# A change to a kernel

A Trainium2 kernel in raw Bass. Each change is traced through the code before it is run; then its result is given, and at the end why.

## The inputs

The reference program's inputs, by name, type and shape:

~~~text
L0_attn_x: float32 [4, 2048, 256]
L0_attn_W_in: float32 [256, 264]
L0_attn_b_in: float32 [264]
L0_attn_W_g: float32 [264, 8]
L0_attn_b_g: float32 [8]
L0_attn_W_out: float32 [264, 256]
L0_attn_b_out: float32 [256]
L0_ffn_wg: float32 [32, 256]
L0_ffn_w1: float32 [32, 256, 256]
L0_ffn_w2: float32 [32, 256, 256]
L0_ffn_w3: float32 [32, 256, 256]
L0_ffn_sw1: float32 [256, 256]
L0_ffn_sw2: float32 [256, 256]
L0_ffn_sw3: float32 [256, 256]
~~~

## The kernel

This version passes the check below. Parts that the changes do not touch are left out, as marked.

~~~python
import concourse.bass as bass
from concourse import mybir
from contextlib import ExitStack
F32 = mybir.dt.float32
F32R = mybir.dt.float32r
BF16 = mybir.dt.bfloat16
I32 = mybir.dt.int32
U32 = mybir.dt.uint32
ALU = mybir.AluOpType
ACT = mybir.ActivationFunctionType
X = mybir.AxisListType.X
P = 128
D = 256
KD = D // P
B, S = 4, 2048
N = B * S
TILES = N // P
GT = 4
GN = GT * P
GROUPS = N // GN
SD = 8
E = 32
# ... lines 23 to 25 left out
CAP = int(1.25 * N * K / E)
PAIR = 2 * P
PAIRS = CAP // PAIR - 1
STRIDE = CAP + PAIR
LOGIT_ROW = 64
GATE_COLS = LOGIT_ROW + E
NORM_CHUNKS = ((0,), (1,), (2, 3), (4, 5, 6, 7), (8, 9, 10, 11), (12, 13, 14, 15))
ROW = D + 1 + E
# ... lines 34 to 38 left out
SLOTS = 4
POOL_ADDS = range(13, CHUNKS - 1, 2)
A_PAIRS = N // PAIR
EPS_LN = 1e-5
EPS_W = 1e-9
# ... lines 44 to 49 stand in the diff
    ctx = ExitStack()
    with ctx:
        def sb(name, shape, dt=F32):
            return ctx.enter_context(nc.sbuf_tensor(name, shape, dt))
# ... lines 54 to 63 left out
        w_hl = [sb(f"w_hl{n}", [P, 6, KD, D], F32R) for n in range(2)]
        raw = sb("raw", [P, 3, KD * D])
        rows = [sb(f"rows{n}", [P, GT, ROW]) for n in range(SLOTS)]
# ... lines 67 to 71 left out
        yw = sb("yw", [P, 2, D])
        ident = sb("ident", [P, P])
        before = sb("before", [P, P], BF16)
        ones = sb("ones", [P, P], BF16)
# ... lines 76 to 88 left out
        ex = sb("ex", [P, GT, E])
# ... lines 90 to 99 left out
        sel_sum = sb("sel_sum", [P, GT])
        dest_top = sb("dest_top", [P, GT, 8])
        dest_idx = [sb(f"dest_idx{n}", [P, GT, K], U32) for n in range(SLOTS)]
        seen_new = sb("seen_new", [P, E])
# ... lines 104 to 110 stand in the diff
            wch = sb_first("wch", [P, KD, D])
            wcl = sb_first("wcl", [P, KD, D])
            wgh = sb_first("wgh", [P, KD, GATE_COLS])
            wgl = sb_first("wgl", [P, KD, GATE_COLS])
# ... lines 115 to 138 stand in the diff
        def carve(parts, n):
            at[0] += n
            return scratch[0:parts, at[0] - n:at[0]]
        s_win = carve(P, KD * (D + SD)).rearrange("p (k c) -> p k c", k=KD)
# ... lines 143 to 154 left out
        s_norm = [carve(P, SLOTS * GT) for _ in range(3)]
        xt, pb = bank("xt"), bank("pb")
        h1, h3, yb, gb = bank("h1"), bank("h3"), bank("yb"), bank("gb")
        ls = [bank("ls0"), bank("ls1")]
        banks = [xt, pb, h1, h3, yb, gb] + ls
# ... lines 160 to 166 stand in the diff
        setup_loaded = sem("setup_loaded")
        small_loaded = sem("small_loaded")
        bias_moved = sem("bias_moved")
# ... lines 170 to 194 left out
        h3_ready = sem("h3_ready")
# ... lines 196 to 199 left out
        down_ready = sem("down_ready")
# ... lines 201 to 215 left out
        scattered = [sem(f"scattered{n}") for n in range(SLOTS)]
        cnt_ready = sem("cnt_ready")
        count_step = sem("count_step")
        counts_ready = sem("counts_ready")
        zero_ready = sem("zero_ready")
# ... lines 221 to 224 left out
        row_loaded = [sem(f"row_loaded{n}") for n in range(len(row_in))]
        meta_taken = sem("meta_taken")
        y_ready = sem("y_ready")
        added = [sem(f"added{n}") for n in range(PAIRS + 1)]
# ... lines 229 to 253 left out
        def y_buf(c):
# ... lines 255 to 258 left out
        def norm_chunk(g):
            return next(n for n, groups in enumerate(NORM_CHUNKS) if g in groups)
        def norm_cols(chunk):
            groups = NORM_CHUNKS[chunk]
            return slice(groups[0] % SLOTS * GT, (groups[-1] % SLOTS + 1) * GT)
        def norm_column(g):
            return g % SLOTS * GT
        def tile_cols(a, t):
            return a[:, :].rearrange("p (k t c) -> p k t c", k=KD, t=2)[:, :, t, :]
# ... lines 268 to 282 stand in the diff
            def __init__(self, eng, name):
                self.eng, self.pairs, self.fifths = eng, eng.alloc_register(name + "_pair"), \
                    eng.alloc_register(name + "_fifth")
                eng.reg_mov(self.pairs, 0)
                eng.reg_mov(self.fifths, 0)
                self.flags, self.flag = eng.alloc_register(name + "_flags"), eng.alloc_register(name + "_flag")
            def load_flags(self):
                low = self.eng.value_load(flags[0:1, 0:1], min_val=0, max_val=2 ** (E // 2) - 1)
                high = self.eng.value_load(flags[0:1, E // 2:E // 2 + 1], min_val=0, max_val=2 ** (E // 2) - 1)
                self.eng.reg_mov(self.flags, high)
                self.eng.reg_mul(self.flags, self.flags, 2 ** (E // 2))
                self.eng.reg_add(self.flags, self.flags, low)
            def next_flag(self):
                self.eng.reg_alu(self.flag, self.flags, 1, ALU.bitwise_and)
                self.eng.reg_alu(self.flags, self.flags, 1, ALU.logical_shift_right)
                return self.eng.snap(self.flag)
            def now(self):
                return self.eng.snap(self.pairs)
            def fifths_now(self):
                return self.eng.snap(self.fifths)
            def next(self, slot):
                self.eng.reg_add(self.pairs, self.pairs, 1)
                if slot == PAIRS:
                    self.eng.reg_add(self.fifths, self.fifths, 1)
# ... lines 307 to 312 left out
        def _(sp):
            def load_x(g):
                if g >= SLOTS:
                    sp.wait_ge(x_loaded[g % SLOTS], 16 * (g // SLOTS))
                sp.dma_start(x_all[:, GT * g:GT * g + GT, :],
                             x_flat[GN * g:GN * g + GN, :].rearrange("(t p) c -> p t c", p=P)
                             ).then_inc(x_loaded[g % SLOTS], 16)
# ... lines 320 to 322 left out
            sp.dma_start(s_wr, wg).then_inc(wr_loaded, 16)
# ... lines 324 to 329 left out
            with sp.Fori(0, A_PAIRS) as q:
                sp.wait_ge(z_ready, 2 * q + 2)
                sp.dma_start(y_dram[bass.ds(q * PAIR, PAIR), :].rearrange("(t p) c -> p t c", p=P),
                             yw[:, :, :]).then_inc(z_stored, 16)
            def load_raw(e, n):
                sp.wait_ge(wh_ready, 3 * e + 1 + n)
                sp.wait_ge(wl_ready, 3 * e + 1 + n)
                sp.dma_start(raw_view(n), (w1, w3, w2)[n][bass.ds(e, 1), :, :].rearrange("a (k p) n -> p (a k) n", p=P)
                             ).then_inc(raw_loaded[n], 16)
            zeros = sp.alloc_register("sp_zeros")
            sp.reg_mov(zeros, 0)
            def store_zeros(e):
                n = sp.value_load(n_rows[0:1, bass.ds(e, 1)], min_val=0, max_val=CAP)
                stores = sp.value_load(n_zeros[0:1, bass.ds(e, 1)], min_val=1, max_val=PAIRS)
                with sp.Fori(0, stores) as j:
                    row = nc.s_assert_within(e * STRIDE + n + j * PAIR, 0, E * STRIDE - PAIR,
                                             skip_runtime_bounds_check_because="the last store starts before the "
                                             "fifth pair, or there is one store, behind at most CAP rows")
                    sp.dma_start(slot_rows[bass.ds(row, PAIR), :].rearrange("(t p) c -> p t c", p=P),
                                 zero_rows).then_inc(zeros_stored, 16)
                    sp.reg_add(zeros, zeros, 16)
            sp.wait_ge(state_low, A_PAIRS)
            sp.wait_ge(state_high2, A_PAIRS)
# ... lines 353 to 366 stand in the diff
                    sp.reg_add(transposed, transposed, 1)
                this_taken, this_transposed, stored = sp.snap(taken), sp.snap(transposed), sp.snap(zeros)
                if zeros_too:
                    sp.wait_ge(zeros_stored, stored)
                if free:
                    sp.wait_ge(xt_ready, this_transposed)
# ... lines 373 to 380 stand in the diff
                    else:
                        load_rows(0, 0, buf)
                with sp.If(fifth > 0):
                    load_rows(e, PAIRS, PAIRS - 1)
                    next_first(PAIRS)
                with sp.If(fifth < 1):
                    next_first(PAIRS - 1)
                if ahead:
                    for n in range(3):
                        if ahead > 1:
                            load_raw(e + 2, n)
# ... lines 392 to 404 stand in the diff
            for _ in range(PAIRS):
                sp.reg_add(taken, taken, 1)
                sp.reg_add(transposed, transposed, 1)
# ... lines 408 to 419 left out
        def _(pool):
            pool.memset(ident[:, :], 0.0).then_inc(consts_ready, 1)
            pool.memset(before[:, :], 0.0).then_inc(consts_ready, 1)
            pool.memset(ones[:, :], 1.0).then_inc(consts_ready, 1)
# ... lines 424 to 434 left out
            def hold(sm, value):
                pool.wait_ge(sm, value)
                pool.sem_inc(held, 1)
            for n in range(SLOTS):
                pool.dma_start(primer[0:1, :], wg[n:n + 1, 0:1]).then_inc(scattered[n], 16)
                pool.wait_ge(scattered[n], 16)
            for g in range(GROUPS):
                slot = g % SLOTS
                hold(dispatch_ready, g + 1)
                for t in range(GT):
                    if t == 1:
                        hold(actl_ready, 2 * (2 * g + 2))
                    elif t == 2 and g < GROUPS - 1:
                        hold(h3_ready, 2 * g + 3)
                    elif t == 3 and g < GROUPS - 1:
                        hold(actl_ready, 2 * (2 * g + 3))
                    for k in range(K):
                        pool.indirect_dma_start(
                            slot_rows, bass.IndirectOffsetOnAxis(dest_idx[slot][:, t, k:k + 1], 0),
                            rows[slot][:, t, :], None, bounds_check=slot_bound, oob_is_err=False
                        ).then_inc(scattered[slot], 16)
# ... lines 456 to 461 stand in the diff
                buf = slot
                for t in range(2):
                    hold(y_ready, 2 * p + t + 3)
                    pool.indirect_dma_start(
                        y_dram, bass.IndirectOffsetOnAxis(y_idx[:, buf, t:t + 1], 0), y_out[buf][:, t, :], None,
                        bounds_check=token_bound, oob_is_err=False, compute_op=ALU.add).then_inc(added[buf], 16)
                count.next(slot)
# ... lines 469 to 484 stand in the diff
            pool.sem_inc(held, 1)
            hold(xh_ready, count.now() + (A_PAIRS + 1))
            hold(xl_ready, count.now() + (A_PAIRS + 1))
            for c in range(CHUNKS):
                pool.dma_start(y_buf(c), y_dram[tail_tokens(c), :].rearrange("(t p) c -> p t c", p=P)
                               ).then_inc(y_loaded[c], 16)
            for c in POOL_ADDS:
                pool.wait_ge(gated, c + 1)
                nc.gpsimd.tensor_tensor(s_all[:, tail_tiles(c), :], s_all[:, tail_tiles(c), :],
                                        x_all[:, tail_tiles(c), :], ALU.add).then_inc(out_ready_pool, 1)
        @block.tensor
        def _(pe):
            mm = nc.tensor.matmul
# ... lines 498 to 527 left out
            mm(ls[0][0:1, 0:D], s_one, s_bout, start=False, stop=True).then_inc(setup_pe, 1)
# ... lines 529 to 534 left out
            def up(p, wts, cols, between=None):
                pe.wait_ge(xh_ready, p + 1)
                pe.wait_ge(xl_ready, p + 1)
                for n, (dst, taken, made) in enumerate(((h1, silu_ready, h1_ready), (h3, act_ready, h3_ready))):
                    if not is_zero(p):
                        pe.wait_ge(taken, p)
                    for m in range(KD):
                        for k in range(KD):
                            out = dst[:, m * PAIR:m * PAIR + PAIR]
                            high = wts[:, 2 * n, k, m * P:m * P + P]
                            low = wts[:, 2 * n + 1, k, m * P:m * P + P]
                            mm(out, high, xh[:, k, cols], start=(k == 0), stop=False)
                            mm(out, low, xh[:, k, cols], start=False, stop=False)
                            ins = mm(out, high, xl[:, k, cols], start=False, stop=(k == KD - 1))
                    ins.then_inc(made, 1)
                    if n == 0 and between is not None:
                        between()
            def down(p, wts, taken):
# ... lines 553 to 555 left out
                for t in range(2):
                    pe.wait_ge(acth_ready, 2 * p + t + 1)
                    pe.wait_ge(actl_ready, 2 * p + t + 1)
                    for k in range(KD):
                        c = k * PAIR + t * P
                        dst = yb[:, t * D:t * D + D]
# ... lines 562 to 564 left out
                ins.then_inc(down_ready, 1)
# ... lines 566 to 577 left out
            def s_inputs(p):
                i = p % 2
                for t in range(2):
                    dst = ls[t]
# ... lines 582 to 588 left out
            def add_states(p, i):
                pe.wait_ge(state_high2, p + 1)
                pe.wait_ge(state_low, p + 1)
                for t in range(2):
                    cols = slice(i * PAIR + t * P, i * PAIR + t * P + P)
                    mm(ls[t][:, 0:D], state_hl[:, cols], wo[:, :], start=False, stop=True).then_inc(ls_ready, 1)
# ... lines 595 to 601 left out
            def gate_inputs(p):
# ... lines 603 to 609 left out
                dst = gb[0:GATE_COLS, 0:PAIR]
# ... lines 611 to 628 left out
            for p in range(A_PAIRS):
# ... lines 630 to 636 left out
                def meanwhile():
                    if has_next:
                        gate_inputs(p + 1)
                    if p > 0:
                        down(p - 1, w_hl[1], [(z_ready, 2 * p - 2)])
# ... lines 642 to 644 left out
                        positions(g)
                up(p, w_hl[1], region(i), meanwhile)
                if has_next:
# ... lines 648 to 654 stand in the diff
                pe.wait_ge(xh_ready, q + A_PAIRS)
                pe.wait_ge(xl_ready, q + A_PAIRS)
                transposes(row_in[buf])
            def down_before(q, wts):
# ... lines 659 to 680 stand in the diff
        def _(sc):
            av = nc.scalar.activation
            n_setup = [0]
# ... lines 684 to 697 left out
            def normalise(g, tiles):
                slot = g % SLOTS
                sc.wait_ge(norm_ready, norm_chunk(g) + 1)
                if g >= SLOTS:
                    sc.wait_ge(scattered[slot], g // SLOTS * SCATTERS + 16)
# ... lines 703 to 724 left out
            def split_high(wts, loads, matrices=range(3)):
                for n in matrices:
                    sc.wait_ge(raw_loaded[n], loads)
                    av(wts[:, 2 * n, :, :], raw_view(n), ACT.Copy).then_inc(wh_ready, 1)
            assert n_setup[0] == SETUP_ACT
            def exps(g):
                sc.wait_ge(centred, g + 1)
                av(ex[:, :, :], ex[:, :, :], ACT.Exp).then_inc(exp_ready, 1)
# ... lines 733 to 736 left out
            def take_logits_t(p):
# ... lines 738 to 740 left out
                av(logits_t[:, :], gb[LOGIT_ROW:GATE_COLS, 0:PAIR], ACT.Copy).then_inc(lt_ready, 1)
# ... lines 742 to 748 left out
            def xhigh(p, cols, wait=None):
                sc.wait_ge(xt_ready, p + 1)
                if wait is not None:
                    sc.wait_ge(*wait)
                av(xh[:, :, cols], xt[:, :].rearrange("p (k t) -> p k t", k=KD), ACT.Copy).then_inc(xh_ready, 1)
            def silu(p):
                sc.wait_ge(h1_ready, p + 1)
                if not is_zero(p):
                    sc.wait_ge(actl_ready, 2 * p)
                av(act[:, :], h1[:, :], ACT.Silu).then_inc(silu_ready, 1)
            def act_high(p):
                sc.wait_ge(act_ready, p + 1)
                if not is_zero(p):
                    sc.wait_ge(down_ready, p)
                for t in range(2):
                    av(tile_cols(acth, t), tile_cols(act, t), ACT.Copy).then_inc(acth_ready, 1)
            def take_z(p):
                sc.wait_ge(down_ready, p + 1)
                if not is_zero(p):
                    sc.wait_ge(z_stored, 16 * p)
                for t in range(2):
                    av(yw[:, t, :], yb[:, t * D:t * D + D], ACT.Copy).then_inc(z_ready, 1)
            def gates(p):
# ... lines 772 to 776 left out
                av(gate, gb[0:SD, 0:PAIR], ACT.Tanh, bias=gate_bias[:, :], scale=0.5).then_inc(tanh_ready, 1)
# ... lines 778 to 796 left out
            for p in range(A_PAIRS):
# ... lines 798 to 813 left out
                if g < GROUPS - 1:
# ... lines 815 to 817 left out
                act_high(p)
            take_z(A_PAIRS - 1)
            split_high(w_hl[0], 32)
# ... lines 821 to 841 stand in the diff
                if c >= len(banks):
                    sc.wait_ge(gated, c + 1 - len(banks))
                av(bank_tiles(c), y_buf(c), ACT.Silu).then_inc(silu_y, 1)
        @block.vector
        def _(ve):
# ... lines 847 to 853 left out
            for values, n in ((g_max, EG), (g_top, 8), (masked, E), (e_top, 8)):
                const(v.memset(values[:, :, n:n + 4], MARKER))
            const(v.memset(wgh[:, :, :].bitcast(F32), 0.0))
            const(v.memset(wgl[:, :, :].bitcast(F32), 0.0))
            const(v.memset(state_hl[0:96, :].bitcast(F32), 0.0))
            const(v.memset(state_hl[96:P, :].bitcast(F32), 1.0))
# ... lines 860 to 865 stand in the diff
                v.memset(pad[:, n:n + 1], 0.0)
            def statistics(g):
                ve.wait_ge(x_loaded[g % SLOTS], g // SLOTS * 16 + 16)
# ... lines 869 to 875 left out
            def variances(chunk):
                cols = norm_cols(chunk)
                ve.wait_ge(mean_ready, (NORM_CHUNKS[chunk][-1] + 1) * GT)
                v.tensor_scalar(sd[:, cols], mean_var[:, cols, 1], EPS_LN, None, ALU.add).then_inc(var_ready, 1)
            def norm_link(ins, value):
                ins.then_inc(norm_step, 1)
                ve.wait_ge(norm_step, value)
            def norm_prepare(chunk):
# ... lines 884 to 889 left out
                v.tensor_tensor(newton[:, cols], newton[:, cols], half_var[:, cols], ALU.mult).then_inc(norm_step, 1)
# ... lines 891 to 927 left out
            def split_low(wts, splits, matrices=range(3)):
                for n in matrices:
                    ve.wait_ge(wh_ready, splits + n)
                    v.tensor_tensor(wts[:, 2 * n + 1, :, :], raw_view(n), wts[:, 2 * n, :, :].bitcast(F32),
                                    ALU.subtract).then_inc(wl_ready, 1)
            def xlow(p, cols, wait=None):
                ve.wait_ge(xh_ready, p + 1)
                if wait is not None:
                    ve.wait_ge(*wait)
                v.tensor_tensor(xl[:, :, cols], xt[:, :].rearrange("p (k t) -> p k t", k=KD),
                                xh[:, :, cols].bitcast(F32), ALU.subtract).then_inc(xl_ready, 1)
            def gate_act(p):
                ve.wait_ge(h3_ready, p + 1)
                ve.wait_ge(silu_ready, p + 1)
                v.tensor_tensor(act[:, :], act[:, :], h3[:, :], ALU.mult).then_inc(act_ready, 1)
            def act_low(p):
                if not is_zero(p):
                    ve.wait_ge(down_ready, p)
                for t in range(2):
                    ve.wait_ge(acth_ready, 2 * p + t + 1)
                    v.tensor_tensor(tile_cols(actl, t), tile_cols(act, t), tile_cols(acth, t).bitcast(F32),
                                    ALU.subtract).then_inc(actl_ready, 1)
            def recurrence(p, i, starts):
# ... lines 951 to 959 left out
                before = GN - 1 if i == 0 else PAIR - 1
                v.tensor_tensor_scan(states[:, region(i)], gate, omg, 0.0 if starts else states[:, before:before + 1],
                                     ALU.mult, ALU.add).then_inc(states_ready, 1)
# ... lines 963 to 994 left out
            def mark_best(g, marked, values, best):
                settled(route_step, g * ROUTE_STEPS + step[0])
                for t in range(GT):
                    v.match_replace(marked[:, t, :], best[:, t, :].rearrange("p (a b) -> p a b", b=4)[:, 0::2, :],
                                    values[:, t, :], MARK).then_inc(route_step, 1)
# ... lines 1000 to 1014 left out
            def route_weights(g, slot):
# ... lines 1016 to 1020 left out
                v.tensor_tensor(rows[slot][:, :, WCOL:ROW], sel[:, :, :],
                                over(sel_sum[:, :].unsqueeze(2), [P, GT, E]), ALU.mult).then_inc(route_step, 1)
                step[0] += 1
            def route_place(g):
# ... lines 1025 to 1027 left out
                v.scalar_tensor_tensor(dest[:, :, :], dest[:, :, :], FAR, pos, ALU.mult, ALU.add).then_inc(pos_taken, 1)
                with nc.allow_low_precision(reason="small whole numbers"):
                    route_unlinked(g, v.reduce_sum(seen_new[:, :], chosen[:, :, :].rearrange("p t e -> p e t"), X))
                ve.wait_ge(pos_taken, g + 1)
                route_unlinked(g, v.scalar_tensor_tensor(dest[:, :, :], dest[:, :, :], 1.0, chosen[:, :, :],
                                                         ALU.add, ALU.mult))
            def route_send(g, slot):
                settled(route_step, g * ROUTE_STEPS + step[0])
                for t in range(GT):
                    v.max(dest_top[:, t, :], dest[:, t, :]).then_inc(route_step, 1)
                step[0] += GT
# ... lines 1039 to 1044 stand in the diff
            split_low(w_hl[1], 1)
            norm_prepare(1)
            norm_finish(1)
            recurrence(0, 0, True)
# ... lines 1049 to 1052 left out
            for p in range(A_PAIRS):
                g, i = divmod(p, 2)
                slot = g % SLOTS
                has_next = p < A_PAIRS - 1
# ... lines 1057 to 1072 left out
                else:
# ... lines 1074 to 1079 left out
                    gate_act(p)
                    if has_next:
                        states_low(p + 1, 1 - i)
                    act_low(p)
                    if g in (0, 1):
                        statistics(5 + 2 * g)
                    elif g in (3, 4, 7, 8):
                        statistics(g + 5)
                    elif g in (5, 9):
                        statistics(g + 6)
                    if g in (1, 5, 9):
                        variances(norm_chunk(g + 3))
                    if g in (0, 2, 6, 10):
# ... lines 1093 to 1099 stand in the diff
            ve.wait_ge(cnt_ready, 1)
            steps = [0]
            def count_link(ins):
                steps[0] += 1
                ins.then_inc(count_step, 1)
                ve.wait_ge(count_step, steps[0])
            count_link(v.tensor_scalar(counts, cnt, float(CAP), None, ALU.min))
            count_link(v.tensor_scalar(n_zeros_f, counts, float(PAIR), 1.0, ALU.is_lt, ALU.add))
            for m in range(2, PAIRS):
# ... lines 1109 to 1115 stand in the diff
            while width < E // 2:
                cols = E - 2 * width + 1
                count_link(v.scalar_tensor_tensor(flags_f[:, 0:cols], flags_f[:, width:width + cols], float(2 ** width),
                                                  flags_f[:, 0:cols], ALU.mult, ALU.add))
                width *= 2
            v.tensor_copy(flags[:, :], flags_f).then_inc(counts_ready, 1)
            split_low(w_hl[0], 4)
            count = PairCounter(ve, "dve")
            def take_meta(q, buf, fills):
                ve.wait_ge(row_loaded[buf], fills * 16)
                v.tensor_copy(meta[:, bass.ds(q % 4, 1), :, :].rearrange("p a t c -> p (a t) c"),
                              row_in[buf][:, :, TOK:ROW]).then_inc(meta_taken, 1)
            def take_y_before(q, e, buf, uses):
                ve.wait_ge(meta_taken, q)
                ve.wait_ge(down_ready, q + A_PAIRS)
                if not is_zero(uses):
                    ve.wait_ge(added[buf], uses)
                for t in range(2):
                    m = meta[:, bass.ds((q + 3) % 4, 1), t, :].rearrange("p a c -> p (a c)")
                    v.tensor_copy(y_idx[:, buf, t:t + 1], m[:, 0:1])
                    v.tensor_scalar(y_out[buf][:, t, :], yb[:, t * D:t * D + D], m[:, bass.ds(e + 1, 1)], None,
                                    ALU.mult).then_inc(y_ready, 1)
            ve.wait_ge(z_stored, 16 * A_PAIRS)
# ... lines 1139 to 1164 stand in the diff
                ve.wait_ge(silu_y, c + 1)
                res = s_all[:, tail_tiles(c), :]
                v.tensor_tensor(res, bank_tiles(c), res, ALU.mult).then_inc(gated, 1)
                if c not in POOL_ADDS:
                    ve.wait_ge(gated, c + 1)
                    v.tensor_tensor(res, res, x_all[:, tail_tiles(c), :], ALU.add).then_inc(out_ready, 1)
# ... lines 1171 to 1175 left out
def kernel(**inputs):
# ... lines 1177 to 1180 left out
    arrays, args = {}, []
    for name in _INS:
        a = np.ascontiguousarray(inputs[name])
        arrays[name] = a
        args.append(nc.dram_tensor(name, a.shape, mybir.dt.from_np(a.dtype), kind="ExternalInput").ap())
# ... lines 1186 to 1189 left out
~~~

## The check

Each version is built for the chip and then run in the instruction-level simulator with its race detector on. The run must end, and the outputs must be finite and agree with the reference within bounds. A version can fail by a data race, a semaphore race, a deadlock, NaN or inf, wrong values, a read of memory that it has not written, or a refusal by the build. The simulator fills memory that was never written with NaN and refuses most reads of bytes that still belong to an earlier tile.

## Change 1, to the kernel above

~~~diff
--- before.py
+++ after.py
@@ -44,6 +44,8 @@
 MARKER = -8.0
 MARK = 8.0
 SCATTERS = 16 * GT * K
+ALL_SCATTERED = 16 + SCATTERS * (GROUPS // SLOTS)
+AHEAD = 3
 NORM_STEPS = 4
 ROUTE_STEPS = 32
 def build(nc, x, w_in, b_in, w_g, b_g, w_out, b_out, wg, w1, w2, w3, sw1, sw2, sw3, out):
@@ -104,7 +106,7 @@
         seen = sb("seen", [P, E], BF16)
         pad = sb("pad", [P, 2])
         warm = sb("warm", [1, 1])
-        primer = sb("primer", [2, 1])
+        primer = sb("primer", [4, 1])
         with ExitStack() as first_phase:
             def sb_first(name, shape, dt=F32R):
                 return first_phase.enter_context(nc.sbuf_tensor(name, shape, dt))
@@ -115,24 +117,26 @@
             logits_t = sb_first("logits_t", [E, PAIR], F32)
             wo = sb_first("wo", [P, D])
             state_hl = sb_first("state_hl", [P, GN])
-        y_more = [sb(f"y_more{n}", [P, 2 * D]) for n in range(2)]
+            seen_two = sb_first("seen_two", [P, GROUPS, 2], BF16)
+        y_more = [sb(f"y_more{n}", [P, 2 * D]) for n in range(PAIRS)]
         meta = sb("meta", [P, 4, 2, 1 + E])
         flags = sb("flags", [1, E], I32)
         n_zeros = sb("n_zeros", [1, E], I32)
         n_rows = sb("n_rows", [1, E], I32)
+        landed = sb("landed", [1, 2 * AHEAD * SLOTS], I32)
         y_idx = sb("y_idx", [P, PAIRS + 1, 2], U32)
         gate, omg, states = raw[0:SD, 0, 0:PAIR], raw[0:SD, 1, 0:PAIR], raw[0:SD, 2, :]
         norm_scratch = [raw[:, 0, PAIR + n * SLOTS * GT:PAIR + (n + 1) * SLOTS * GT] for n in range(3)]
         sel = raw[:, 0, 2 * PAIR - GT * E:].rearrange("p (t e) -> p t e", t=GT)
         dest = raw[:, 1, PAIR:PAIR + GT * E].rearrange("p (t e) -> p t e", t=GT)
         counts, n_zeros_f, n_tmp = (logits[:, n, :] for n in range(3))
+        needed = ex[0:1, :, :].rearrange("p t e -> p (t e)")[:, 0:2 * AHEAD * GROUPS]
+        needed_sum = dest_top[0:1, :, :].rearrange("p t e -> p (t e)")[:, 0:2 * AHEAD * SLOTS]
         has_fifth = seen_new[0:1, :].bitcast(I32)
         flags_f = logits[0:1, 3, :]
         zero_rows = rows[1][:, 0:2, :]
-        row_in = [rows[0][:, 0:2, :], rows[0][:, 2:4, :], rows[2][:, 0:2, :], rows[2][:, 2:4, :], rows[1][:, 2:4, :]]
-        y_flat = [yw[:, :, :].rearrange("p t c -> p (t c)")] \
-            + [rows[3][:, :, :].rearrange("p t c -> p (t c)")[:, n * 2 * D:(n + 1) * 2 * D] for n in range(2)] \
-            + [t[:, :] for t in y_more]
+        row_in = [rows[0][:, 2:4, :], rows[1][:, 2:4, :], rows[2][:, 0:2, :], rows[0][:, 0:2, :], rows[2][:, 2:4, :]]
+        y_flat = [yw[:, :, :].rearrange("p t c -> p (t c)")] + [t[:, :] for t in y_more]
         y_out = [flat.rearrange("p (t c) -> p t c", t=2) for flat in y_flat]
         scratch = s_all[:, :, :].rearrange("p t c -> p (t c)")
         at = [0]
@@ -160,7 +164,7 @@
         def bank_tiles(c):
             return banks[c % len(banks)][:, :].rearrange("p (t c) -> p t c", t=CHUNK)
         pos = pb[:, 0:GT * E].rearrange("p (t e) -> p t e", t=GT)
-        cnt = pb[:, 0:E]
+        cnt, cnt_two = pb[:, 0:E], pb[:, E:E + 2 * (GROUPS - 1)]
         x_loaded = [sem(f"x_loaded{n}") for n in range(SLOTS)]
         win_loaded = sem("win_loaded")
         wr_loaded = sem("wr_loaded")
@@ -268,15 +272,27 @@
         def region(i):
             return slice(i * PAIR, i * PAIR + PAIR)
         def expert_loop(eng, section):
-            section(0, 0, True)
-            with eng.Fori(0, E // 2 - 1) as i:
-                section(i * 2 + 1, 1, False)
-                section(i * 2 + 2, 0, False)
-            section(E - 1, 1, False)
+            with eng.Fori(0, E // 2 - 2) as i:
+                section(i * 2 + 2, 0)
+                section(i * 2 + 3, 1)
+            section(E - 2, 0)
+            section(E - 1, 1)
+        class Body:
+            def __init__(self, e, next_buf, next_fill, prev_e, y_buf, y_uses):
+                self.e, self.w_slot, self.next_buf, self.next_fill = e, e % 2, next_buf, next_fill
+                self.prev_e, self.y_buf, self.y_uses = prev_e, y_buf, y_uses
+        first_three = (Body(0, 0, 1, None, None, 0), Body(0, 1, 1, 0, 1, 0), Body(0, 2, 1, 0, 2, 0))
+        next_two = (Body(1, 3, 2, 0, 3, 0), Body(1, 0, 2, 1, 4, 0))
+        fourth_of_0 = Body(0, 1, 2, 1, 0, 0)
+        third_of_1, fourth_of_1 = Body(1, 2, 2, 0, 1, 32), Body(1, 3, 3, 1, 2, 32)
+        def fifth_of(e, fifths):
+            return Body(e, PAIRS, fifths + 1, e, PAIRS, fifth_adds(fifths))
         def next_fills(e, slot):
             return e + 1 + (slot == PAIRS - 1)
         def adds_done(e, slot):
             return 32 * e + 16 * (slot == 0)
+        def fifth_adds(fifths):
+            return 32 * fifths + 48
         def adds_before(e, slot):
             return adds_done(e - (slot == 0), slot)
         class PairCounter:
@@ -353,14 +369,14 @@
             sp.wait_ge(dispatch_ready, GROUPS)
             for n in range(3):
                 load_raw(0, n)
-            sp.wait_ge(counts_ready, 1)
-            sp.wait_ge(zero_ready, 1)
-            store_zeros(0)
-            for n in range(SLOTS):
-                sp.wait_ge(scattered[n], 16 + SCATTERS * (GROUPS // SLOTS))
             taken, transposed = sp.alloc_register("sp_taken"), sp.alloc_register("sp_transposed")
             sp.reg_mov(taken, 0)
             sp.reg_mov(transposed, A_PAIRS)
+            def rows_landed(e, j):
+                for n in range(SLOTS):
+                    at = (e * AHEAD + j) * SLOTS + n
+                    value = sp.value_load(landed[0:1, at:at + 1], min_val=16 + SCATTERS * (n == 0), max_val=ALL_SCATTERED)
+                    sp.wait_ge(scattered[n], value)
             def load_rows(e, j, buf, free=True, zeros_too=False):
                 if free:
                     sp.reg_add(taken, taken, 1)
@@ -373,8 +389,10 @@
                     sp.wait_ge(meta_taken, this_taken)
                 sp.dma_start(row_in[buf], slot_rows[bass.ds(e * STRIDE + j * PAIR, PAIR), :]
                              .rearrange("(t p) c -> p t c", p=P)).then_inc(row_loaded[buf], 16)
+            def is_fifth(e):
+                return sp.value_load(has_fifth[0:1, bass.ds(e, 1)], min_val=0, max_val=1)
             def section(e, ahead):
-                fifth = sp.value_load(has_fifth[0:1, bass.ds(e, 1)], min_val=0, max_val=1)
+                fifth = is_fifth(e)
                 def next_first(buf):
                     if ahead:
                         load_rows(e + 1, 0, buf, zeros_too=True)
@@ -392,13 +410,42 @@
                             if n == 0:
                                 store_zeros(e + 2)
                         load_rows(e + 1, n + 1, n)
-            load_rows(0, 0, PAIRS - 1, False, zeros_too=True)
-            for n in range(3):
-                load_rows(0, n + 1, n, False)
+            sp.wait_ge(counts_ready, 1)
+            sp.wait_ge(zero_ready, 1)
+            store_zeros(0)
+            sp.wait_ge(counts_ready, 2)
+            rows_landed(0, 0)
+            sp.wait_ge(scattered[0], ALL_SCATTERED)
+            load_rows(0, 0, 3, False, zeros_too=True)
+            rows_landed(0, 1)
+            load_rows(0, 1, 0, False)
             for n in range(3):
                 load_raw(1, n)
             store_zeros(1)
-            with sp.Fori(0, E - 2) as e:
+            rows_landed(0, 2)
+            sp.wait_ge(scattered[1], ALL_SCATTERED)
+            load_rows(0, 2, 1, False)
+            rows_landed(1, 0)
+            sp.wait_ge(scattered[2], ALL_SCATTERED)
+            load_rows(1, 0, 2, False, zeros_too=True)
+            rows_landed(1, 1)
+            load_rows(1, 1, 3)
+            for n in range(3):
+                load_raw(2, n)
+            store_zeros(2)
+            for n in range(SLOTS):
+                sp.wait_ge(scattered[n], ALL_SCATTERED)
+            load_rows(0, 3, 0)
+            sp.wait_ge(counts_ready, 3)
+            fifth = is_fifth(0)
+            with sp.If(fifth > 0):
+                load_rows(0, PAIRS, 1)
+                load_rows(1, 2, PAIRS)
+            with sp.If(fifth < 1):
+                load_rows(1, 2, 1)
+            load_rows(1, 3, 2)
+            section(1, 2)
+            with sp.Fori(2, E - 2) as e:
                 section(e, 2)
             section(E - 2, 1)
             section(E - 1, 0)
@@ -456,6 +503,8 @@
             pool.wait_ge(z_stored, 16 * A_PAIRS)
             pool.dma_start(primer[0:1, :], wg[0:1, 0:1]).then_inc(added[PAIRS], 16)
             pool.dma_start(primer[1:2, :], wg[0:1, 0:1]).then_inc(added[0], 16)
+            pool.dma_start(primer[2:3, :], wg[0:1, 0:1]).then_inc(added[3], 16)
+            pool.dma_start(primer[3:4, :], wg[0:1, 0:1]).then_inc(added[3], 16)
             count = PairCounter(pool, "pool")
             def add_pair(slot):
                 p = count.now()
@@ -469,16 +518,33 @@
             def all_added(e):
                 for slot in range(PAIRS):
                     pool.wait_ge(added[slot], adds_done(e, slot))
-                pool.wait_ge(added[PAIRS], 32 * count.fifths_now() + 16)
-            def section(e, w_slot, is_first):
+                pool.wait_ge(added[PAIRS], fifth_adds(count.fifths_now()))
+            def section(e, w_slot):
                 def body(slot):
-                    if not (is_first and slot == 0):
-                        add_pair(slot)
-                    if slot == 0 and not is_first:
+                    add_pair(slot)
+                    if slot == 0:
                         all_added(e)
                 slots(pool, count, body)
-            pool.wait_ge(counts_ready, 1)
+            pool.wait_ge(counts_ready, 3)
             count.load_flags()
+            count.next(0)
+            for body in first_three[1:] + next_two[:1]:
+                add_pair(body.y_buf)
+            pool.wait_ge(added[1], 32)
+            pool.wait_ge(added[2], 32)
+            pool.wait_ge(added[3], 64)
+            add_pair(next_two[1].y_buf)
+            add_pair(fourth_of_0.y_buf)
+            pool.wait_ge(added[PAIRS], fifth_adds(0))
+            pool.wait_ge(added[0], 48)
+            with pool.If(count.next_flag() > 0):
+                add_pair(PAIRS)
+            add_pair(third_of_1.y_buf)
+            pool.wait_ge(added[PAIRS], fifth_adds(count.fifths_now()))
+            pool.wait_ge(added[1], 64)
+            add_pair(fourth_of_1.y_buf)
+            with pool.If(count.next_flag() > 0):
+                add_pair(PAIRS)
             expert_loop(pool, section)
             add_pair(0)
             all_added(E)
@@ -648,7 +714,9 @@
                     s_inputs(p + 1)
             down(A_PAIRS - 1, w_hl[1], [(z_ready, 2 * A_PAIRS - 2)])
             pe.wait_ge(seen_ready, GROUPS + 1)
-            mm(cnt, ones[:, :], seen[:, :], start=True, stop=True).then_inc(cnt_ready, 1)
+            mm(cnt, ones[:, :], seen[:, :], start=True, stop=True)
+            mm(cnt_two, ones[:, :], seen_two[:, 1:GROUPS, :].rearrange("p g e -> p (g e)"),
+               start=True, stop=True).then_inc(cnt_ready, 1)
             count = PairCounter(pe, "pe")
             def look_ahead(q, buf, fills):
                 pe.wait_ge(row_loaded[buf], fills * 16)
@@ -659,22 +727,40 @@
                 down(q + (A_PAIRS - 1), wts, [(y_ready, q * 2)])
             look_ahead(0, PAIRS - 1, 1)
             pe.wait_ge(z_ready, 2 * A_PAIRS)
-            pe.wait_ge(counts_ready, 1)
+            pe.wait_ge(counts_ready, 3)
             count.load_flags()
-            def section(e, w_slot, is_first):
-                def body(slot):
-                    q = count.now()
-                    fills = count.fifths_now() + 1 if slot == PAIRS else next_fills(e, slot)
-                    up(q + A_PAIRS, w_hl[w_slot], bass.ds((q % 2) * PAIR, PAIR),
-                       lambda: look_ahead(q + 1, slot, fills))
-                    if slot > 0:
-                        down_before(q, w_hl[w_slot])
-                    elif not is_first:
-                        down_before(q, w_hl[1 - w_slot])
-                    count.next(slot)
+            def pair(w_slot, next_buf, next_fill, w_before):
+                q = count.now()
+                up(q + A_PAIRS, w_hl[w_slot], bass.ds((q % 2) * PAIR, PAIR),
+                   lambda: look_ahead(q + 1, next_buf, next_fill))
+                if w_before is not None:
+                    down_before(q, w_hl[w_before])
+            def head_pair(body, slot=0):
+                pair(body.w_slot, body.next_buf, body.next_fill, None if body.prev_e is None else body.prev_e % 2)
+                count.next(slot)
+            def splits_ready(e):
                 pe.wait_ge(wh_ready, e * 3 + 6)
                 pe.wait_ge(wl_ready, e * 3 + 6)
+            def section(e, w_slot):
+                def body(slot):
+                    pair(w_slot, slot, count.fifths_now() + 1 if slot == PAIRS else next_fills(e, slot),
+                         w_slot if slot > 0 else 1 - w_slot)
+                    count.next(slot)
+                splits_ready(e)
                 slots(pe, count, body)
+            splits_ready(0)
+            for body in first_three:
+                head_pair(body)
+            splits_ready(1)
+            for body in next_two:
+                head_pair(body)
+            head_pair(fourth_of_0)
+            with pe.If(count.next_flag() > 0):
+                head_pair(fifth_of(0, count.fifths_now()), PAIRS)
+            head_pair(third_of_1)
+            head_pair(fourth_of_1)
+            with pe.If(count.next_flag() > 0):
+                head_pair(fifth_of(1, count.fifths_now()), PAIRS)
             expert_loop(pe, section)
             down_before(count.now(), w_hl[1])
         @block.scalar
@@ -821,21 +907,36 @@
             av(warm[:, :], iota_f[0:1, 0:1], ACT.Silu)
             count = PairCounter(sc, "act")
             xhigh(A_PAIRS, region(0), (h3_ready, A_PAIRS - 1))
-            sc.wait_ge(counts_ready, 1)
+            sc.wait_ge(counts_ready, 3)
             count.load_flags()
-            def section(e, w_slot, is_first):
+            def pair(splits=(), w_next=None, loads=None, after_down=False, slot=0):
+                q = count.now()
+                p = q + A_PAIRS
+                silu(p)
+                xhigh(p + 1, bass.ds(((q + 1) % 2) * PAIR, PAIR), (h3_ready, p))
+                act_high(p)
+                if after_down:
+                    sc.wait_ge(down_ready, p)
+                if splits:
+                    split_high(w_hl[w_next], loads, splits)
+                count.next(slot)
+            def section(e, w_slot):
                 def body(slot):
-                    q = count.now()
-                    p = q + A_PAIRS
-                    silu(p)
-                    xhigh(p + 1, bass.ds(((q + 1) % 2) * PAIR, PAIR), (h3_ready, p))
-                    act_high(p)
                     if slot < 3 and not (isinstance(e, int) and e == E - 1):
-                        if slot == 0:
-                            sc.wait_ge(down_ready, p)
-                        split_high(w_hl[1 - w_slot], e * 16 + 48, (slot,))
-                    count.next(slot)
+                        pair((slot,), 1 - w_slot, e * 16 + 48, slot == 0, slot)
+                    else:
+                        pair(slot=slot)
                 slots(sc, count, body)
+            for n in range(3):
+                pair((n,), 1, 48, n == 0)
+            for _ in range(3):
+                pair()
+            with sc.If(count.next_flag() > 0):
+                pair(slot=PAIRS)
+            pair((0, 1), 0, 64, True)
+            pair((2,), 0, 64)
+            with sc.If(count.next_flag() > 0):
+                pair(slot=PAIRS)
             expert_loop(sc, section)
             for c in range(CHUNKS):
                 sc.wait_ge(y_loaded[c], 16)
@@ -860,6 +961,7 @@
             ve.wait_ge(consts_ready, 9)
             const(v.tensor_copy(first_row[:, :], first_row_f[0:1, :]))
             assert n_const[0] == DVE_CONSTS
+            v.memset(seen_two[:, 0, :], 0.0)
             v.memset(seen[:, :], 0.0).then_inc(seen_ready, 1)
             def settled(sm, value, n=0):
                 ve.wait_ge(sm, value)
@@ -1039,6 +1141,8 @@
                 ve.wait_ge(route_step, g * ROUTE_STEPS + step[0])
                 v.tensor_scalar(dest_idx[slot][:, :, :], dest_top[:, :, 0:K], -1.0, None, ALU.add
                                 ).then_inc(dispatch_ready, 1)
+                if g < GROUPS - 1:
+                    v.tensor_tensor(seen_two[:, g + 1, :], seen_two[:, g, :], seen_new[:, 0:2], ALU.add)
                 v.tensor_tensor(seen[:, :], seen[:, :], seen_new[:, :], ALU.add).then_inc(seen_ready, 1)
                 assert step[0] == ROUTE_STEPS, step[0]
             xlow(0, region(0))
@@ -1093,7 +1197,7 @@
                         norm_prepare(norm_chunk(g + 2))
                     if g == 0:
                         norm_finish(2)
-            ve.wait_ge(scattered[1], 16 + SCATTERS * (GROUPS // SLOTS))
+            ve.wait_ge(scattered[1], ALL_SCATTERED)
             v.memset(rows[1][:, 0:2, 0:TOK], 0.0)
             v.memset(rows[1][:, 0:2, WCOL:ROW], 0.0)
             v.memset(rows[1][:, 0:2, TOK:TOK + 1], FAR).then_inc(zero_ready, 1)
@@ -1109,7 +1213,15 @@
                 count_link(v.tensor_scalar(n_tmp, counts, float(PAIR * m), None, ALU.is_lt))
                 count_link(v.tensor_tensor(n_zeros_f, n_zeros_f, n_tmp, ALU.add))
             count_link(v.tensor_copy(n_rows[:, :], counts[0:1, :]))
-            count_link(v.tensor_copy(n_zeros[:, :], n_zeros_f[0:1, :]))
+            v.tensor_copy(n_zeros[:, :], n_zeros_f[0:1, :]).then_inc(counts_ready, 1)
+            count_link(v.memset(needed, 1.0))
+            for j in range(AHEAD):
+                dst = needed.rearrange("p (e j g) -> p j e g", e=2, j=AHEAD)[:, j, :, 1:GROUPS]
+                count_link(v.tensor_scalar(dst, cnt_two[0:1, :].rearrange("p (g e) -> p e g", e=2),
+                                           float(PAIR * (j + 1)), None, ALU.is_lt))
+            count_link(v.reduce_sum(needed_sum.rearrange("p (j n) -> p j n", n=SLOTS),
+                                    needed.rearrange("p (j m n) -> p j n m", m=GROUPS // SLOTS, n=SLOTS), X))
+            v.tensor_scalar(landed[:, :], needed_sum, float(SCATTERS), 16.0, ALU.mult, ALU.add).then_inc(counts_ready, 1)
             count_link(v.tensor_scalar(flags_f, counts[0:1, :], float(PAIR * PAIRS), None, ALU.is_gt))
             count_link(v.tensor_copy(has_fifth, flags_f))
             width = 1
@@ -1139,26 +1251,47 @@
             v.memset(pad[:, 0:1], 0.0).then_inc(y_ready, 2)
             take_meta(0, PAIRS - 1, 1)
             xlow(A_PAIRS, region(0), (h3_ready, A_PAIRS - 1))
-            ve.wait_ge(counts_ready, 1)
+            ve.wait_ge(counts_ready, 3)
             count.load_flags()
-            def section(e, w_slot, is_first):
+            def pair(next_buf, next_fill, before, splits=(), w_next=None, split=None, after_down=False, slot=0):
+                q = count.now()
+                p = q + A_PAIRS
+                take_meta(q + 1, next_buf, next_fill)
+                xlow(p + 1, bass.ds(((q + 1) % 2) * PAIR, PAIR), (h3_ready, p))
+                gate_act(p)
+                act_low(p)
+                if before is not None:
+                    take_y_before(q, *before)
+                if after_down:
+                    ve.wait_ge(down_ready, p)
+                if splits:
+                    split_low(w_hl[w_next], split, splits)
+                count.next(slot)
+            def head_pair(body, **more):
+                pair(body.next_buf, body.next_fill,
+                     None if body.prev_e is None else (body.prev_e, body.y_buf, body.y_uses), **more)
+            def section(e, w_slot):
                 def body(slot):
-                    q = count.now()
-                    p = q + A_PAIRS
                     fifths = count.fifths_now()
-                    take_meta(q + 1, slot, fifths + 1 if slot == PAIRS else next_fills(e, slot))
-                    xlow(p + 1, bass.ds(((q + 1) % 2) * PAIR, PAIR), (h3_ready, p))
-                    gate_act(p)
-                    act_low(p)
-                    if not (is_first and slot == 0):
-                        take_y_before(q, e - 1 if slot == 0 else e, slot,
-                                      fifths * 32 + 16 if slot == PAIRS else adds_before(e, slot))
+                    args = (slot, fifths + 1 if slot == PAIRS else next_fills(e, slot),
+                            (e - 1 if slot == 0 else e, slot,
+                             fifth_adds(fifths) if slot == PAIRS else adds_before(e, slot)))
                     if slot < 3 and not (isinstance(e, int) and e == E - 1):
-                        if slot == 0:
-                            ve.wait_ge(down_ready, p)
-                        split_low(w_hl[1 - w_slot], e * 3 + 7, (slot,))
-                    count.next(slot)
+                        pair(*args, splits=(slot,), w_next=1 - w_slot, split=e * 3 + 7, after_down=slot == 0, slot=slot)
+                    else:
+                        pair(*args, slot=slot)
                 slots(ve, count, body)
+            for n in range(3):
+                head_pair(first_three[n], splits=(n,), w_next=1, split=7, after_down=n == 0)
+            for body in next_two:
+                head_pair(body)
+            head_pair(fourth_of_0)
+            with ve.If(count.next_flag() > 0):
+                head_pair(fifth_of(0, count.fifths_now()), slot=PAIRS)
+            head_pair(third_of_1, splits=(0, 1), w_next=0, split=10, after_down=True)
+            head_pair(fourth_of_1, splits=(2,), w_next=0, split=10)
+            with ve.If(count.next_flag() > 0):
+                head_pair(fifth_of(1, count.fifths_now()), slot=PAIRS)
             expert_loop(ve, section)
             take_y_before(count.now(), E - 1, 0, adds_before(E, 0))
             for c in range(CHUNKS):
~~~

### Trace

**Step 1, the hunks in order.**
- Constants `ALL_SCATTERED`, `AHEAD`.
- `primer` grows to 4 rows.
- New `seen_two` (first phase), `landed`; `y_more` goes from 2 to `PAIRS`; views `needed` (ex), `needed_sum` (dest_top); `row_in` and `y_flat` re-mapped.
- `cnt_two` in the `pb` bank.
- `expert_loop` starts at expert 2; `Body` tables; `fifth_adds`.
- SP: partial scatter waits (`rows_landed`), new head of loads.
- Pool: two increments on `added[3]`, a `count.next(0)`, a head of adds.
- PE: `cnt_two` matmul, `pair`/`head_pair`, head.
- ACT and DVE: the same head; DVE writes `seen_two` and `landed`; `counts_ready` now reaches 3.

**Step 2, space and overlaps.** `row_in` has five entries and slot `PAIRS` is the fifth, so PAIRS = 4. First-phase bytes per partition: wch 2048, wcl 2048, wgh 768, wgl 768, logits_t 1024, wo 1024, state_hl 2048 = 9728, plus seen_two 64 = 9792. The second phase: y_more 8192, meta 1056, three 128s, landed 96, y_idx 40 = 9768. Barring padding, the growth is about 64 bytes. Does y_idx (9728..9768) hit seen_two? The last read of seen_two is the `cnt_two` matmul, and `ve.wait_ge(cnt_ready, 1)` stands before any later write to y_idx. That closes it, and likewise flags, n_rows and landed over state_hl, since TensorE matmuls complete in program order.

**Step 3, counting.** `cnt` is pb columns 0..31 and `cnt_two` 32..61, each a start-and-stop matmul. The second `start=True` clears bits, not data, as the Trainium skill's PSUM page states, so cnt survives. `seen_two[g]` sums groups 0..g-1 and is written before `seen_ready` rises in the same group. `needed` for (e, j, g) is 1 when the count before g is below 256(j+1); column g = 0 stays 1 from the memset. The reduction over m with g = 4m + n gives groups per slot n; 24 sums fit the 32 columns of dest_top. `landed` = sum·SCATTERS + 16, integers in I32. Every link passes through `count_link`, and `counts_ready` goes 1 (n_zeros), 2 (landed), 3 (flags). SP waits for 1 before n_rows, for 2 before `landed`, for 3 before `is_fifth`.

**Step 4, can a partial wait on `scattered[n]` be met by later groups' increments?** The Trainium skill's DMA page warns that two in-flight DMAs sharing one semaphore fill each other's count. Here ACT's `normalise(g)` waits `scattered[slot]` ≥ g//SLOTS·SCATTERS + 16, a full group, before touching the slot again. Assuming the unseen lines keep group g+4's dispatch behind that normalisation, its scatters add only after group g has landed. The values in `landed` are group boundaries, so no mixed wait appears in the printed lines.

**Step 5, row buffers.** Pairs: q0 = e0p0 in buffer 3, q1 in 0, q2 in 1, q3 = e1p0 in 2, q4 in 3, q5 = e0p3 in 0, then the optional fifth of 0 in 1, e1p2 in 4 or 1, e1p3 in 2. The `Body` entries give next buffers 0,1,2,3,0,1 with fills 1,1,1,2,2,2, which agree. In expert 2, `next_fills` gives 3,3,3,4, which matches. rows[0], rows[1] and rows[2] are overwritten only after `ALL_SCATTERED` on that slot.

**Step 6, y buffers.** Results of q0..q4 go to y_out 1,2,3,4,0 with uses 0. A fifth uses 4 at 48 = 16 primer + 32. third_of_1 takes buffer 1 at 32, and fourth_of_1 takes 2 at 32. At expert 2: slot 0 needs 48 = 16 + 32, slots 1 and 2 need 64, slot 3 needs 64 = 32 primer + 32. All agree.

**Step 7, Pool's pair counter.** `add_pair` reads `p = count.now()`, does `hold(y_ready, 2 * p + t + 3)`, and ends with `count.next(slot)`. Before the change the body was `if not (is_first and slot == 0): add_pair(slot)`; nothing in it advanced the count for the skipped slot. Could the left-out `slots` helper advance it? PE, ACT and DVE call `count.next(slot)` in their own bodies under the same helper, which would then count twice. So the old first add ran with p = 0 and waited for 3 and 4.

DVE supplies: `v.memset(pad[:, 0:1], 0.0).then_inc(y_ready, 2)` gives 2, then each `take_y_before` adds 2. After the take at q = 1, y_ready is 4. Old waits 3, 4 matched it exactly.

The new code has `count.next(0)` before the loop of adds. The first `add_pair` now has p = 1 and holds for 5 and 6. Those come only after the take at q = 2. Is that a hang at once? PE, ACT and DVE go on past q = 1, since y_buf 2 has uses 0, so Pool follows one pair late.

**Step 8, does the lag wedge the head?** The result taken at q4 (y_out[4]) is added with p = 4, holding 11 and 12; the q5 take brings y_ready to 2 + 10 = 12. A fifth at q6 waiting for 48 on `added[4]` can therefore be served. third_of_1 reuses buffer 1, whose add held 5 and 6. In the middle, a buffer is reused three or more pairs later, so a lag of one is absorbed.

**Step 9, the last add.** Let T be the number of pairs. The head adds seven results plus fifths, the sections and the closing `add_pair(0)` add the others: T adds in all. On DVE there are T takes, the last after `expert_loop`: y_ready ends at 2 + 2T. The last Pool add has p = T instead of T - 1, so it holds for 2T + 3 and then 2T + 4. Neither is reached, and no printed DVE line increments y_ready after the last take.

A second witness: `hold(xh_ready, count.now() + (A_PAIRS + 1))`. `xhigh` runs for pairs up to A_PAIRS + T, giving A_PAIRS + T + 1 increments. With the count at T that is met; at T + 1 it asks for one more than exists. Both counts show that the extra `next` has no pair behind it.

**Step 10, what then waits.** Pool never issues the `y_dram` loads into `y_buf(c)`, so ACT stays at `sc.wait_ge(y_loaded[c], 16)` and DVE at `silu_y`. No other engine raises y_ready.

**Step 11, remaining places.** The two primer DMAs on `added[3]` write separate partitions, and the later wait of 64 needs both plus q2's adds. ACT and DVE split counts (48, 7, then 64, 10) follow e·16 + 48 and e·3 + 7 for e = 0, 1. Nothing there comes before the hang with certainty.

**Step 12, weighing.** The off-by-one on Pool's counter is met on every schedule, at the last add. Possible but weaker is a race report around partial scatters, which step 4 closes as far as the printed lines go. The forecast is that the run stops with Pool waiting for a y_ready value that is never produced.

Verdict before the run: it deadlocks (chance of passing: 6 in 100).

### Result

The version deadlocked.

~~~text
DeadlockException: Deadlock detected!
simulate(): machine quiescent with 5 timeline(s) still parked — deadlock:
  Core 0: PL waits for an instruction of its own.
  The program has branches, so an instruction said to be still to come may never run.
  Core 0: PL is stuck at I-1692 (EventSemaphore, just before kernel.py:514): added4 (Sem180) is 48 and must be >= 80. PL I-1722 (DMACopy, kernel.py:514) would add 16, but comes 13 instructions after this wait, on the same engine; 9 more instructions would add to it.
  Core 0: PE is stuck at I-15646 (FusedRegOps, just before kernel.py:628): y_ready (Sem175) is 22 and must be >= 24. DVE I-13517 (TensorScalarPtr, kernel.py:1248) adds 1 on each pass of its loop, and DVE is stuck in that loop at I-15927; 41 more instructions would add to it.
  Core 0: DVE is stuck at I-15927 (FusedRegOps, just before kernel.py:1247): added2 (Sem178) is 32 and must be >= 64. PL I-1701 (DMACopy, kernel.py:514) would add 16, but comes 3 instructions after I-1692, where PL is stuck; 9 more instructions would add to it.
  Core 0: SP is stuck at I-893 (DMACopy, kernel.py:353): wl_ready (Sem167) is 14 and must be >= 15. DVE I-13546 (TensorTensor, kernel.py:1033) adds 1 on each pass of its loop, and DVE is stuck in that loop at I-15927; 8 more instructions would add to it.
  Core 0: ACT is stuck at I-9906 (EventSemaphore, just before kernel.py:850): act_ready (Sem136) is 44 and must be >= 45. DVE I-13485 (TensorTensor, kernel.py:1044) adds 1 on each pass of its loop, and DVE is stuck in that loop at I-15927; 19 more instructions would add to it.
~~~

## Trying a fix

Pool waits for `added4` ≥ 80 and holds 48: one primer (16) and the two adds of buffer 4 (32). Since `fifth_adds(fifths)` is 32·fifths + 48, its count says one fifth. `add_pair(next_two[1].y_buf)` passes slot 4, equal to PAIRS, so the closing `count.next(slot)` counts an ordinary pair as a fifth. Expert 0 had none; after `third_of_1` Pool waits for adds nobody issued. DVE then lacks `added2` = 64 from `fourth_of_1`, and the others starve. The head's new call set this off. The other engines count head pairs with slot 0, and Pool must too, while still using buffer 4. The defect behind it, which steps 7 and 9 found, is the leading `count.next(0)`: it makes the last `y_ready` hold unreachable, so it goes too.

~~~diff
--- before.py
+++ after.py
@@ -507,5 +507,5 @@
             pool.dma_start(primer[3:4, :], wg[0:1, 0:1]).then_inc(added[3], 16)
             count = PairCounter(pool, "pool")
-            def add_pair(slot):
+            def add_pair(slot, counted=None):
                 p = count.now()
                 buf = slot
@@ -515,5 +515,5 @@
                         y_dram, bass.IndirectOffsetOnAxis(y_idx[:, buf, t:t + 1], 0), y_out[buf][:, t, :], None,
                         bounds_check=token_bound, oob_is_err=False, compute_op=ALU.add).then_inc(added[buf], 16)
-                count.next(slot)
+                count.next(slot if counted is None else counted)
             def all_added(e):
                 for slot in range(PAIRS):
@@ -528,5 +528,4 @@
             pool.wait_ge(counts_ready, 3)
             count.load_flags()
-            count.next(0)
             for body in first_three[1:] + next_two[:1]:
                 add_pair(body.y_buf)
@@ -534,5 +533,5 @@
             pool.wait_ge(added[2], 32)
             pool.wait_ge(added[3], 64)
-            add_pair(next_two[1].y_buf)
+            add_pair(next_two[1].y_buf, 0)
             add_pair(fourth_of_0.y_buf)
             pool.wait_ge(added[PAIRS], fifth_adds(0))
~~~

Pool's fifths now rise only under a flag, so without a fifth of expert 0 it waits for 48, which buffer 4 reaches. Its pair number starts at 0, so the first add holds for 3 and 4 and the last for 2T + 1 and 2T + 2, the latter being the final `y_ready`. The `xh_ready` hold is met as well. What remains is a race or a wrong count later on that the early stop hid. Chance of passing: 80 in 100.

The patched version passed the check.

The pass confirms both edits together: Pool gets past its wait on `added[PAIRS]`, and the last `y_ready` hold is met. Neither edit ran alone, and the patched version was not run on a chip. The patch cures the fault and gives up no overlap or part of the change, since buffer 4 is still used for `next_two[1]`. The printed code shows no other place to mend.

## Why change 1 failed

The deciding rule comes from `next`: it adds one to `fifths` when its argument equals `PAIRS`, so that argument must name the kind of pair, not its y buffer. A true fifth of expert 0 would raise both sides of the wait by 32, so the wait hangs on any data. In the earlier kernel, as far as the printed lines show (the `slots` helper is left out), only true fifths went through slot `PAIRS`, which kept the two meanings together. A chip would wait for ever at the same place (not run).

The second fault has its own rule: Pool's pair number must equal the number of adds before it, because `hold(y_ready, 2 * p + t + 3)` leaves no spare increment at the last add.

The trace in hindsight. The outcome was reached by a wrong cause: Pool's pair count was blamed, not its count of fifths.

Step 9 decided it. Its arithmetic holds: the last hold would ask 2T + 4 against 2T + 2. That is a second real fault, latent in the run. The patched version deletes that `count.next(0)`; its hang was not run.

Step 10 is false: "ACT stays at `sc.wait_ge(y_loaded[c], 16)`"; ACT stopped at `act_ready` 44, needing 45, and DVE stopped at `added2` 32, needing 64, not at `silu_y`. Step 12 is false: Pool "waiting for a y_ready value"; it waits for `added4` 80.

Step 6 said "All agree" on DVE's waits but never ran Pool's `fifths` through `add_pair(next_two[1].y_buf)`. Step 7 inferred what the left-out `slots` does from the printed bodies, and step 4 rests on left-out dispatch lines.

To carry over. When a helper's argument served as both buffer index and pair kind, and new calls pass buffers in another order, recompute every counter the helper steps for each call, and each wait built from those counters.
